# A change to a kernel

A Trainium2 kernel in Tile. Each change is traced through the code before it is run; then its result is given, and at the end why.

## The inputs

From the reference program:

~~~python
kernel_name = 'mk_flamingo_gated_d2_seqx_r4_2cfd16'
~~~

The reference program's inputs, by name, type and shape:

~~~text
x: float32 [4, 512, 512]
ctx_1024: float32 [4, 512, 256]
g_xattn: float32 [2]
g_ffn: float32 [2]
L0_xattn_Wq: float32 [128, 256]
L0_xattn_bq: float32 [128]
L0_xattn_Wk: float32 [128, 256]
L0_xattn_bk: float32 [128]
L0_ffn_Wg: float32 [8, 512, 512]
L0_ffn_Wu: float32 [8, 512, 512]
L0_ffn_Wd: float32 [8, 512, 512]
L0_ffn_Ga: float32 [2, 512, 64]
L0_ffn_Gb: float32 [2, 64, 512]
L0_ffn_Ua: float32 [2, 512, 64]
L0_ffn_Ub: float32 [2, 64, 512]
L0_ffn_Da: float32 [2, 512, 64]
L0_ffn_Db: float32 [2, 64, 512]
L0_ffn_Wr: float32 [512, 8]
L0_ffn_temperature: float32 [1]
L1_xattn_Wq: float32 [512, 512]
L1_xattn_bq: float32 [512]
L1_xattn_Wk: float32 [256, 512]
L1_xattn_bk: float32 [512]
L1_xattn_Wv: float32 [256, 512]
L1_xattn_bv: float32 [512]
L1_xattn_Wkv_dca: float32 [256, 1024]
L1_xattn_bkv_dca: float32 [1024]
L1_xattn_qn_w: float32 [32]
L1_xattn_qn_b: float32 [32]
L1_xattn_kn_w: float32 [32]
L1_xattn_kn_b: float32 [32]
L1_xattn_kn_dca_w: float32 [32]
L1_xattn_kn_dca_b: float32 [32]
L1_xattn_Wo: float32 [512, 512]
L1_xattn_bo: float32 [512]
L1_ffn_rms_weight: float32 [512]
L1_ffn_router_w: float32 [512, 8]
L1_ffn_w_gate: float32 [8, 512, 256]
L1_ffn_w_up: float32 [8, 512, 256]
L1_ffn_w_down: float32 [8, 256, 512]
L1_ffn_sw_gate: float32 [512, 256]
L1_ffn_sw_up: float32 [512, 256]
L1_ffn_sw_down: float32 [256, 512]
~~~

## The kernel

This version passes the check below. Parts that the changes do not touch are left out, as marked.

~~~python
import math
from contextlib import ExitStack
import concourse.bass as bass
import concourse.tile as tile
from concourse import mybir
from concourse.masks import make_identity
from concourse._compat import with_exitstack
FP = mybir.dt.float32
BF = mybir.dt.bfloat16
I32 = mybir.dt.int32
AF = mybir.ActivationFunctionType
ALU = mybir.AluOpType
AX = mybir.AxisListType
PSUM = bass.MemoryType.PSUM
P = 128
B, S, D = 4, 512, 512
NT = B * S // P
NC = D // P
TB = S // P
# ... lines 20 to 22 left out
ZONE_LOW = math.log(GOLDEN_LOWER / (1.0 - GOLDEN_LOWER))
ZONE_HIGH = 2.0**-23
CD = 256
H, HD, DCA = 16, 32, 16
S2 = S - DCA
E1, F1 = 8, 256
SLOTS0 = 5
SLOTS = (2 * B * S + E1 * (P - 1)) // P
# ... lines 31 to 39 stand in the diff
    tc: tile.TileContext,
    x: bass.AP,
    ctx_t: bass.AP,
    dca_t: bass.AP,
    cols: bass.AP,
    rows: bass.AP,
    wq0_t: bass.AP,
    wk0_t: bass.AP,
# ... lines 48 to 69 left out
):
    nc = tc.nc
    const = ctx.enter_context(tc.tile_pool(name="const", bufs=1))
    small = ctx.enter_context(tc.tile_pool(name="small", bufs=4))
    xlnp = tc.alloc_tile_pool(name="xlnp", bufs=2)
    xp = tc.alloc_tile_pool(name="x0", bufs=1)
    x_sb = xp.tile([P, NT, D], FP, tag="x", name="x0_sb")
    phase = []
    def open_psum(name, banks):
        phase[:] = [tc.alloc_tile_pool(name=name, bufs=1, space=PSUM), banks]
    def close_psum():
        phase[0].release()
    def bank(name):
        return phase[0].tile([P, 512], FP, tag="bank", bufs=phase[1], name=name)
    def two_banks(name):
        return phase[0].tile([P, 2, 512], FP, tag="two", bufs=2, name=name)
    open_psum("psum0", 4)
    evacuated = [0]
    def evacuate(dst, src):
        evacuated[0] += 1
        if evacuated[0] % 2:
            nc.scalar.copy(dst, src)
        else:
            nc.vector.tensor_copy(dst, src)
    def load_rows(dst, src):
        nc.sync.dma_start(out=dst, in_=src.rearrange("(c p) f -> p c f", p=P))
    def load_ctx(pool, b):
        t = pool.tile([P, CD // P, S], FP, tag="ctx", name=f"ctx_{b}")
        load_rows(t, ctx_t[b])
        return t
    xT = const.tile([P, NC, B * S], FP, tag="xT", name="xT")
    ident = const.tile([P, P], FP, tag="ident", name="ident")
    make_identity(nc, ident)
    cols_sb = const.tile([P, N_COLS], FP, tag="cols", name="cols_sb")
    gt = const.tile([P, 5], FP, tag="gt", name="gt")
    tg = const.tile([P, 4], FP, tag="tg", name="tg")
# ... lines 106 to 109 left out
    before = const.tile([P, P], BF, tag="before", name="before")
# ... lines 111 to 138 left out
    nc.gpsimd.affine_select(
        before, before, pattern=[[1, P]], compare_op=ALU.is_gt, fill=0.0, base=0, channel_multiplier=-1
    )
    nc.gpsimd.iota(
        lanes, pattern=[[1, P]], base=0, channel_multiplier=0, allow_small_or_imprecise_dtypes=True
    )
    for k, (first, step) in enumerate(((0, 1), (B * S, 1), (-B * S, -1))):
        nc.gpsimd.iota(
            lane[:, k : k + 1],
            pattern=[[0, 1]],
            base=first,
            channel_multiplier=step,
            allow_small_or_imprecise_dtypes=True,
        )
    def rsqrt(src, shape, scale, eps):
        a = small.tile(shape, FP, tag="rs_a", name="rs_a")
        r = small.tile(shape, FP, tag="rs_r", name="rs_r")
        t = small.tile(shape, FP, tag="rs_t", name="rs_t")
        nc.vector.tensor_scalar(a, src, scale, eps, ALU.mult, ALU.add)
        nc.scalar.activation(t, a, AF.Sqrt)
        nc.vector.reciprocal(r, t)
        nc.vector.tensor_tensor(t, r, r, ALU.mult)
        nc.vector.tensor_tensor(t, t, a, ALU.mult)
        nc.vector.tensor_scalar(t, t, -0.5, 1.5, ALU.mult, ALU.add)
        nc.vector.tensor_tensor(r, r, t, ALU.mult)
        return r
    def normed_transposed(b, rms, table=None):
        st = small.tile([P, TB, 6], FP, tag="ln_st", name="ln_st")
        mv = small.tile([P, TB, 2], FP, tag="ln_mv", name="ln_mv")
        for t in range(TB):
            nc.vector.bn_stats(st[:, t, :], x_sb[:, b * TB + t, :])
            nc.vector.bn_aggr(mv[:, t, :], st[:, t, :])
        r = rsqrt(mv[:, :, 1], [P, TB], 1.0, 1e-5)
        if rms:
            ms = small.tile([P, TB], FP, tag="ln_ms", name="ln_ms")
            nc.vector.tensor_tensor(ms, r, r, ALU.mult)
            nc.vector.tensor_tensor(ms, ms, mv[:, :, 1], ALU.mult)
            q = rsqrt(ms, [P, TB], 1.0, 1e-6)
            r2 = small.tile([P, TB], FP, tag="ln_r2", name="ln_r2")
            nc.vector.tensor_tensor(r2, r, q, ALU.mult)
            r = r2
        for t in range(TB):
            i = b * TB + t
            xln = xlnp.tile([P, D], FP, tag="xln", name=f"xln_{i}")
            nc.vector.tensor_scalar(
                xln, x_sb[:, i, :], mv[:, t, 0:1], r[:, t : t + 1], ALU.subtract, ALU.mult
            )
            if table is not None:
                nc.sync.dma_start(out=table[i * P : (i + 1) * P, :D], in_=xln)
            tp = bank(f"xlnT_{i}").rearrange("p (c q) -> p c q", c=NC)
            for c in range(NC):
                nc.tensor.transpose(tp[:, c, :], xln[:, c * P : (c + 1) * P], ident)
            dst = xT[:, :, i * P : (i + 1) * P]
            if rms:
                w = cols_sb[:, C_RMS : C_RMS + NC].unsqueeze(2).to_broadcast([P, NC, P])
                nc.vector.tensor_tensor(dst, tp, w, ALU.mult)
            else:
                evacuate(dst, tp)
    def over_experts(v):
        return v.unsqueeze(2).to_broadcast([P, NT, E0])
    def top_two(pool, v):
        picked = []
        for k in range(2):
            m = pool.tile([P, NT], FP, tag=f"top_m{k}", name=f"top_m{k}")
            nc.vector.tensor_reduce(m, v, AX.X, ALU.max)
            sc = pool.tile([P, NT, E0], FP, tag="top_sc", name="top_sc")
# ... lines 205 to 226 left out
    def places(pool, sel):
# ... lines 228 to 232 left out
        pp = bank("places")[:, :n]
        for w, v, first in ((before, sel, True), (all_ones, run, False)):
            nc.tensor.matmul(
                pp, lhsT=w, rhs=v.rearrange("p i e -> p (i e)"), start=first, stop=not first
# ... lines 237 to 273 left out
    def slot_tiles(sp, tiles, table, total, width, rms):
# ... lines 275 to 284 left out
        def turn(j):
            t = tiles[j]
            tp = bank(f"gotT_{t.name}").rearrange("p (c q) -> p c q", c=NC)
# ... lines 288 to 315 left out
        def turn_mid(j):
            t = tiles[j]
            tp = bank(f"midT_{t.name}")[:, :width].rearrange("p (c q) -> p c q", c=nf)
# ... lines 319 to 322 left out
        def down(j):
            t = tiles[j]
            py = bank(f"y_{t.name}")
            for f in range(nf):
                nc.tensor.matmul(
                    py, lhsT=t.mid_t[:, f, :], rhs=t.down(f), start=(f == 0), stop=(f == nf - 1)
# ... lines 329 to 355 left out
    def load_expert0(e):
        tiles = []
# ... lines 358 to 363 left out
    with tc.tile_pool(name="att0", bufs=2) as wk:
# ... lines 365 to 368 left out
        for b in range(B):
            ctx_sb = ctxs.pop(b)
# ... lines 371 to 373 left out
            for name, w, col in (("q", wq0_sb, C_BQ0), ("k", wk0_sb, C_BK0)):
                pp = bank(f"{name}0p_{b}")
                for c in range(CD // P):
                    nc.tensor.matmul(
                        pp,
                        lhsT=w[:, c, :],
                        rhs=ctx_sb[:, c, :],
                        start=(c == 0),
                        stop=(c == CD // P - 1),
                    )
                t = wk.tile([P, S], FP, tag=name, name=f"{name}0_{b}")
                nc.vector.tensor_scalar(t, pp, cols_sb[:, col : col + 1], None, ALU.add)
                qk.append(t)
            q_t, k_t = qk
            a_t = wk.tile([P, TB, S], FP, tag="a_t", name=f"a_t_{b}")
            for m in range(TB):
                pe = bank(f"e0_{b}_{m}")
                nc.tensor.matmul(
                    pe, lhsT=q_t[:, m * P : (m + 1) * P], rhs=k_t, start=True, stop=True
                )
                nm = small.tile([P, 1], FP, tag="a_nm", name="a_nm")
                nc.vector.tensor_reduce(nm, pe, AX.X, ALU.max, negate=True)
                att = wk.tile([P, S], FP, tag="att", bufs=3, name=f"att_{b}_{m}")
                sm = small.tile([P, 1], FP, tag="a_sm", name="a_sm")
                nc.scalar.activation(att, pe, AF.Exp, bias=nm, accum_out=sm)
                rs = small.tile([P, 1], FP, tag="a_rs", name="a_rs")
                nc.vector.reciprocal(rs, sm)
                nc.vector.tensor_scalar(att, att, rs, None, ALU.mult)
                tp = bank(f"attT_{b}_{m}").rearrange("p (c q) -> p c q", c=TB)
                for c in range(TB):
                    nc.tensor.transpose(tp[:, c, :], att[:, c * P : (c + 1) * P], ident)
                evacuate(a_t[:, :, m * P : (m + 1) * P], tp)
            normed_transposed(b, False)
            for t in range(TB):
                i = b * TB + t
                po = bank(f"xm_{i}")
                for c in range(NC):
                    nc.tensor.matmul(
                        po,
                        lhsT=xT[:, c, i * P : (i + 1) * P],
# ... lines 414 to 417 left out
                nc.vector.scalar_tensor_tensor(
                    x_sb[:, i, :], po, tg[:, 0:1], x_sb[:, i, :], ALU.mult, ALU.add
                )
                nc.sync.dma_start(out=sum0[i * P : (i + 1) * P, :], in_=x_sb[:, i, :])
    att0.close()
    for b in range(B):
        normed_transposed(b, False, table0)
    xp.release()
    att1 = ExitStack()
    wp1 = att1.enter_context(tc.tile_pool(name="wp1", bufs=1))
# ... lines 428 to 437 stand in the diff
        row0 = wk.tile([P, NT, E0], FP, tag="row0", name="row0")
        col0 = wk.tile([P, NT, E0], FP, tag="col0", name="col0")
        idx0 = wk.tile([P, E0, NT], I32, tag="idx0", name="idx0")
        most = wk.tile([P, 1], I32, tag="most", name="most")
        with tc.tile_pool(name="route0", bufs=1) as rp:
            def wide(name):
                return rp.tile([P, NT, E0], FP, tag=name, name=name)
            def thin(name):
                return rp.tile([P, NT], FP, tag=name, name=name)
            def shares(w, name):
                s, rs = thin(f"{name}_s"), thin(f"{name}_r")
                nc.vector.tensor_reduce(s, w, AX.X, ALU.add)
                nc.vector.tensor_scalar(rs, s, 1e-8, None, ALU.max)
                nc.vector.reciprocal(rs, rs)
                nc.vector.tensor_tensor(w, w, over_experts(rs), ALU.mult)
            z = wide("z")
            nc.vector.tensor_scalar(z, router_logits(wr0_sb, "lg0"), rtemp, None, ALU.mult)
            dist = wide("dist")
            nc.scalar.activation(dist, z, AF.Sigmoid)
            nc.vector.tensor_scalar(dist, dist, -GOLDEN_CENTER, None, ALU.add)
            zone, high = wide("zone"), wide("high")
            nc.vector.tensor_scalar(high, dist, -1.0, None, ALU.mult)
            nc.vector.tensor_tensor(dist, dist, high, ALU.max)
            nc.vector.tensor_scalar(zone, z, ZONE_LOW, None, ALU.is_ge)
            nc.vector.tensor_scalar(high, z, ZONE_HIGH, None, ALU.is_le)
            nc.vector.tensor_tensor(zone, zone, high, ALU.mult)
            fb = wide("fb")
            nc.scalar.activation(w0, dist, AF.Exp, scale=-1.0 / 0.1)
            nc.scalar.activation(fb, dist, AF.Exp, scale=-1.0 / 0.3)
            nc.vector.tensor_tensor(w0, w0, zone, ALU.mult)
            none, some = thin("none"), thin("some")
            nc.vector.tensor_reduce(none, w0, AX.X, ALU.add)
# ... lines 470 to 472 left out
            oh1, _, oh2, _ = top_two(rp, dist)
# ... lines 474 to 483 left out
            nc.vector.tensor_scalar(w0, w0, tg[:, 2:3], None, ALU.mult)
            nc.scalar.dma_start(
                out=table0[: B * S, D:].rearrange("(i p) e -> p i e", p=P), in_=w0
# ... lines 487 to 511 left out
        def weights0(pool, e, tiles):
            if e < NL0:
                for w, a_t, bb, name in zip(
                    tiles, (ga_t, ua_t, da_t), (gb, ub, db), ("g", "u", "d")
                ):
                    la = pool.tile([R0, 512], FP, tag="la", bufs=2, name=f"la_{name}_{e}")
                    lb = pool.tile([R0, 512], FP, tag="lb", bufs=2, name=f"lb_{name}_{e}")
                    nc.sync.dma_start(out=la, in_=a_t[e])
                    nc.sync.dma_start(out=lb, in_=bb[e])
                    for c in range(4):
                        pl = bank(f"lora_{name}_{e}_{c}")
# ... lines 523 to 526 left out
            return tiles
        def slots0(pool, e, first, n, name, before_first):
            ready = []
            def weights(a):
                if a == 0:
                    ready.append(before_first())
                wg, wu, wd = ready[0]
                return lambda c: (wg[:, c, :], wu[:, c, :]), lambda f: wd[:, f, :]
            return [
                Slots(
                    f"{name}_{e}_{a}",
                    idx0[:, e, first + a : first + a + 1],
# ... lines 539 to 543 left out
        ahead = {}
        def enter(e):
            mine = ahead.pop(e)
            if e + 1 < E0:
                ahead[e + 1] = weights0(wk, e + 1, load_expert0(e + 1))
# ... lines 549 to 552 left out
        ahead[0] = weights0(wk, 0, first_expert0)
        index0(wk, 1, 0, SLOTS0)
        slot_tiles(
            wk,
            [t for e in range(E0) for t in slots0(wk, e, 0, SLOTS0, "s0", lambda e=e: enter(e))],
            table0,
            sum0,
            F0,
            False,
        )
# ... lines 563 to 576 stand in the diff
            h = width // HD
            s = small.tile([P, NC * H], FP, tag="hn_s", bufs=2, name="hn_s")
            t = t.rearrange("p (h d) -> p h d", d=HD)
            nc.vector.tensor_reduce(s[:n, :h], t, AX.X, ALU.add)
            nc.vector.tensor_scalar(s[:n, :h], s[:n, :h], -1.0 / HD, None, ALU.mult)
            nc.vector.tensor_tensor(
                t, t, s[:n, :h].unsqueeze(2).to_broadcast([n, h, HD]), ALU.add
            )
        def squares(pool, raw, n, var):
            sq = pool.tile([P, D], FP, tag="sq", name="sq")
            nc.scalar.activation(sq[:n], raw, AF.Square)
            nc.vector.tensor_reduce(var, heads(sq[:n]), AX.X, ALU.add)
        def head_scaled(raw, n, r):
            nc.gpsimd.tensor_tensor(
                heads(raw), heads(raw), r.unsqueeze(2).to_broadcast([n, H, HD]), ALU.mult
            )
        def transposed(raw, n, name):
            tp = bank(name).rearrange("p (g q) -> p g q", g=NC)
            for g in range(NC):
                nc.tensor.transpose(tp[:, g, :n], raw[:, g * P : (g + 1) * P], ident[:n, :n])
            return tp
        centred(wq1_sb.rearrange("p c d -> p (c d)"), P, NC * D)
        centred(wk1_sb.rearrange("p c d -> p (c d)"), P, CD // P * D)
        centred(bq_sb, P, D)
        centred(bk_sb, P, D)
        with tc.tile_pool(name="dca", bufs=1) as dp:
            nd = B * DCA
            wd_sb = dp.tile([P, CD // P, 2 * D], FP, tag="wdca", name="wdca_sb")
            yd_sb = dp.tile([P, CD // P, nd], FP, tag="yd", name="yd_sb")
            bd_sb = dp.tile([nd, 2 * D], FP, tag="bd", name="bd_sb")
            load_rows(wd_sb, wkv1)
            load_rows(yd_sb, dca_t)
            nc.sync.dma_start(out=bd_sb, in_=rows[R_DCA : R_DCA + 2 * D].partition_broadcast(nd))
            kd = dp.tile([nd, D], FP, tag="kd", name="kd")
            vd = dp.tile([nd, D], FP, tag="vd", name="vd")
            pd = two_banks("pd")
            for z in range(2):
                for c in range(CD // P):
                    nc.tensor.matmul(
                        pd[:nd, z, :],
                        lhsT=yd_sb[:, c, :],
                        rhs=wd_sb[:, c, z * D : (z + 1) * D],
                        start=(c == 0),
                        stop=(c == CD // P - 1),
                    )
            nc.vector.tensor_tensor(kd, pd[:nd, 0, :], bd_sb[:, 0:D], ALU.add)
            nc.vector.tensor_tensor(vd, pd[:nd, 1, :], bd_sb[:, D : 2 * D], ALU.add)
            centred(kd, nd, D)
            var = dp.tile([nd, H], FP, tag="var", name="var")
            squares(dp, kd, nd, var)
# ... lines 627 to 661 stand in the diff
                index0(wk, e, SLOTS0, NT - SLOTS0)
                slot_tiles(
                    wk,
                    slots0(wk, e, SLOTS0, NT - SLOTS0, "x0", lambda w=w: w),
                    table0,
                    sum0,
                    F0,
                    False,
                )
    ffn0.close()
    xp = ctx.enter_context(tc.tile_pool(name="x1", bufs=1, side="right"))
    x_sb = xp.tile([P, NT, D], FP, tag="x", name="x1_sb")
    for b in range(B):
        nc.sync.dma_start(
            out=x_sb[:, b * TB : (b + 1) * TB, :],
# ... lines 677 to 800 stand in the diff
                nc.vector.tensor_tensor(ed, sd, over_keys(md), ALU.subtract)
                nc.scalar.activation(ed, ed, AF.Exp)
# ... lines 803 to 881 stand in the diff
    for b in range(B):
        normed_transposed(b, True, table1)
    xlnp.release()
    with tc.tile_pool(name="exp1", bufs=1, side="right") as wk:
        wgu = wk.tile([P, E1, NC * 2 * F1], FP, tag="wgu", name="wgu")
        wd = wk.tile([P, E1, F1 // P * D], FP, tag="wd", name="wd")
        idx = wk.tile([P, SLOTS], I32, tag="idx", name="idx")
        owner = wk.tile([P, SLOTS], I32, tag="owner", name="owner")
# ... lines 890 to 892 left out
        for name, src in (("swg", sg1), ("swu", su1), ("swd", sd1)):
            t = shp.tile([P, *((2, 512) if name == "swd" else (4, 256))], FP, tag=name, name=name)
            load_rows(t, src)
            shared.append(t)
# ... lines 897 to 899 left out
        with tc.tile_pool(name="route1", bufs=1) as rp:
# ... lines 901 to 911 left out
            nc.vector.tensor_tensor(p2, m2, m1, ALU.subtract)
            nc.scalar.activation(p2, p2, AF.Exp)
            nc.vector.tensor_scalar(p1, p2, 1.0, None, ALU.add)
            nc.vector.reciprocal(p1, p1)
# ... lines 916 to 919 left out
            nc.vector.tensor_scalar(w1, w1, tg[:, 3:4], None, ALU.mult)
            nc.scalar.dma_start(
                out=table1[: B * S, D:].rearrange("(i p) e -> p i e", p=P), in_=w1
            )
            cnt = rp.tile([P, E1], FP, tag="cnt", name="cnt")
            tiles = rp.tile([P, E1], I32, tag="tiles", name="tiles")
            ends = rp.tile([P, E1], FP, tag="ends", name="ends")
            base = rp.tile([P, E1], FP, tag="base", name="base")
            nc.vector.tensor_scalar(cnt, place[:, NT, :], float(P - 1), None, ALU.add)
            nc.vector.tensor_copy(tiles, cnt)
            nc.vector.tensor_scalar(tiles, tiles, 7, None, ALU.arith_shift_right)
# ... lines 931 to 938 left out
            at = rp.tile([P, NT, E1], FP, tag="at", name="at")
# ... lines 940 to 942 left out
            slot = rp.tile([P, 2, NT], FP, tag="slot", name="slot")
# ... lines 944 to 993 left out
        def shared_down(b, mid):
            for t in range(TB):
                i = b * TB + t
                po = bank(f"po_{i}")
                for f in range(F1 // P):
                    nc.tensor.matmul(
                        po,
# ... lines 1001 to 1005 left out
                nc.vector.scalar_tensor_tensor(
                    x_sb[:, i, :], po, tg[:, 3:4], x_sb[:, i, :], ALU.mult, ALU.add
                )
                nc.sync.dma_start(out=out[i * P : (i + 1) * P, :], in_=x_sb[:, i, :])
        mids = []
        for b in range(B):
            mids.append(shared_up(b))
            if b > 0:
                shared_down(b - 1, mids[b - 1])
        shared_down(B - 1, mids[-1])
        shp.release()
        def slots1(pool, j):
# ... lines 1018 to 1025 left out
            def scale(w):
                t = pool.tile([P, E1 + 1], FP, tag="wt", bufs=4, name=f"wt_{j}")
                nc.vector.tensor_tensor(t[:, :E1], w, owners[:, j, :], ALU.mult)
                nc.vector.tensor_reduce(t[:, E1:], t[:, :E1], AX.X, ALU.add)
                return t[:, E1:]
            return Slots(f"s1_{j}", idx[:, j : j + 1], weights, scale)
        with tc.tile_pool(name="slots1", bufs=1) as sp:
            slot_tiles(sp, [slots1(sp, j) for j in range(SLOTS)], table1, out, F1, True)
    close_psum()
def kernel(**inputs):
    import numpy as np
    import concourse.bacc as bacc
    from concourse.bass_utils import run_bass_kernel_spmd
    f = {k: np.asarray(v) for k, v in inputs.items()}
    a0, m0, a1, m1 = "L0_xattn_", "L0_ffn_", "L1_xattn_", "L1_ffn_"
    def swapped(v):
        return np.ascontiguousarray(np.swapaxes(v, -1, -2))
    ctx_t = swapped(f["ctx_1024"])
    cols = [f[a0 + "bq"], f[a0 + "bk"]]
    cols += [
        np.tile(f[a1 + n], P // HD)
# ... lines 1047 to 1055 stand in the diff
        "x": f["x"],
        "ctx_t": ctx_t,
        "dca_t": np.ascontiguousarray(
            ctx_t[:, :, S2:].transpose(1, 0, 2).reshape(CD, B * DCA)
        ),
        "cols": np.ascontiguousarray(np.stack(cols, axis=1)),
        "rows": np.concatenate(rows),
        "wq0_t": swapped(f[a0 + "Wq"]),
# ... lines 1064 to 1074 left out
        "wq1": f[a1 + "Wq"],
        "wk1": wkv[:, :, 0].reshape(CD, D),
        "wv1": wkv[:, :, 1].reshape(CD, D),
        "wkv1": f[a1 + "Wkv_dca"],
        "wo1": f[a1 + "Wo"],
        "wr1": f[m1 + "router_w"],
        "wgu1": np.stack(
            [f[m1 + n].reshape(E1, NC, P, F1) for n in ("w_gate", "w_up")], axis=3
        ).transpose(0, 2, 1, 3, 4).reshape(E1, P, NC * 2 * F1),
        "wd1": f[m1 + "w_down"].reshape(E1, F1 // P, P, D).transpose(0, 2, 1, 3).reshape(E1, P, F1 // P * D),
# ... lines 1085 to 1090 left out
    for name, a in arrays.items():
        a = np.ascontiguousarray(a)
        in_map[f"in_{name}"] = a
        args.append(
            nc.dram_tensor(f"in_{name}", a.shape, mybir.dt.from_np(a.dtype), kind="ExternalInput").ap()
        )
    args.append(nc.dram_tensor("out", (ROWS, D), FP, kind="ExternalOutput").ap())
# ... lines 1098 to 1100 left out
    return r.results[0]["out"][: B * S].reshape(B, S, D)
~~~

## The check

Each version is built for the chip and then run in the instruction-level simulator with its race detector on. The run must end, and the outputs must be finite and agree with the reference within bounds. A version can fail by a data race, a semaphore race, a deadlock, NaN or inf, wrong values, a read of memory that it has not written, or a refusal by the build. The simulator fills memory that was never written with NaN and refuses most reads of bytes that still belong to an earlier tile. Tile gives a tile its slot at its first write; tiles of one tag take their slots in the order in which the code first writes them, while other ready work may be reordered; a deadlock over slots is found when the kernel is built. The race detector takes semaphore waits and drains, with what follows from them, as order. Queue order serves between TensorE's matmuls and transposes, except in the row-tile case below; on another engine it does not order a compute instruction's write after an earlier compute instruction's read, whatever the distance. It also counts as data races, when nothing orders them, two engines on one PSUM bank and 32-partition quadrant, reads included; two matmuls from different row tiles of one tiling mode into one bank and quadrant; and two Pool instructions in which different Q7 cores both read or both write the same 16 partitions, the cores being counted from each operand's start partition. A wait on an engine's compute instruction covers its earlier compute instructions. Most reads of SBUF or PSUM bytes last written under another tensor's name are refused, padding included.

## Change 1, to the kernel above

~~~diff
--- before.py
+++ after.py
@@ -31,9 +31,10 @@
 ROWS = B * S + P
 WIDE = D + E1
 C_BQ0, C_BK0, C_QW, C_QB, C_KW, C_KB, C_DW, C_DB, C_RMS = range(9)
-N_COLS = C_RMS + NC
-R_BQ, R_BK, R_BV, R_BO, R_DCA, R_G = 0, D, 2 * D, 3 * D, 4 * D, 6 * D
-N_ROWS = 6 * D + 5
+C_BV = C_RMS + NC
+N_COLS = C_BV + NC
+R_BQ, R_BK, R_BO, R_DCA, R_G = 0, D, 2 * D, 3 * D, 5 * D
+N_ROWS = 5 * D + 5
 @with_exitstack
 def kernel_body(
     ctx: ExitStack,
@@ -428,10 +429,10 @@
     wq1_sb = wp1.tile([P, NC, D], FP, tag="wq1", name="wq1_sb")
     wk1_sb = wp1.tile([P, CD // P, D], FP, tag="wk1", name="wk1_sb")
     wv1_sb = wp1.tile([P, CD // P, D], FP, tag="wv1", name="wv1_sb")
-    rows_sb = wp1.tile([P, 4 * D], FP, tag="rows", name="rows_sb")
-    kd_bd = wp1.tile([P, B, NC, 4 * DCA + 4], FP, tag="kd_bd", name="kd_bd")
-    vd_bd = wp1.tile([P, B, NC, 4 * DCA], FP, tag="vd_bd", name="vd_bd")
-    qcols = wp1.tile([P, 2], FP, tag="qcols", name="qcols")
+    rows_sb = wp1.tile([P, 3 * D], FP, tag="rows", name="rows_sb")
+    kd_bd = wp1.tile([P, B, NC, 4 * DCA], FP, tag="kd_bd", name="kd_bd")
+    vd_bd = wp1.tile([P, B, D], FP, tag="vd_bd", name="vd_bd")
+    qcols = wp1.tile([P, 4], FP, tag="qcols", name="qcols")
     ones = wp1.tile([P, HD], FP, tag="ones", name="ones")
     with tc.tile_pool(name="exp0", bufs=1) as wk:
         w0 = wk.tile([P, NT, E0], FP, tag="w0", name="w0")
@@ -563,14 +564,18 @@
         load_rows(wq1_sb, wq1)
         load_rows(wk1_sb, wk1)
         load_rows(wv1_sb, wv1)
-        nc.sync.dma_start(out=rows_sb, in_=rows[0 : 4 * D].partition_broadcast(P))
+        nc.sync.dma_start(out=rows_sb, in_=rows[0 : 3 * D].partition_broadcast(P))
         bq_sb = rows_sb[:, R_BQ : R_BQ + D]
         bk_sb = rows_sb[:, R_BK : R_BK + D]
-        bv_sb = rows_sb[:, R_BV : R_BV + D]
         bo_sb = rows_sb[:, R_BO : R_BO + D]
         nc.gpsimd.memset(ones, 1.0)
         nc.vector.tensor_scalar(bo_sb, bo_sb, tg[:, 1:2], None, ALU.mult)
-        nc.vector.tensor_scalar(qcols, cols_sb[:, C_QW : C_QB + 1], HD**-0.5, None, ALU.mult)
+        nc.vector.tensor_scalar(
+            qcols[:, 2:4], cols_sb[:, C_QW : C_QB + 1], HD**-0.5, None, ALU.mult
+        )
+        nc.vector.tensor_scalar(
+            qcols[:, 0:2], qcols[:, 2:4], cols_sb[:, C_KW : C_KW + 1], None, ALU.mult
+        )
         def heads(t):
             return t.rearrange("p (h d) -> p h d", d=HD)
         def centred(t, n, width):
@@ -627,35 +632,45 @@
             r = rsqrt(var, [nd, H], 1.0 / HD, 1e-6)
             head_scaled(kd, nd, r)
             nc.gpsimd.memset(kd_bd, 0.0)
-            nc.gpsimd.memset(vd_bd, 0.0)
-            bw = dp.tile([P, 1], FP, tag="bw", name="bw")
-            nc.vector.tensor_tensor(
-                bw, cols_sb[:, C_KB : C_KB + 1], cols_sb[:, C_KW : C_KW + 1], ALU.subtract
-            )
-            nc.vector.tensor_scalar(bw, bw, 1.0 / HD, None, ALU.mult)
-            for name, raw, dst in (("kdT", kd, kd_bd), ("vdT", vd, vd_bd)):
-                tp = transposed(raw, nd, name)[:, :, :nd].rearrange("p g (b k) -> p b g k", k=DCA)
-                for j in range(4):
-                    rs = slice(j * HD, (j + 1) * HD)
-                    for b in range(B):
-                        to = dst[rs, b, :, j * DCA : (j + 1) * DCA]
-                        if dst is kd_bd:
-                            nc.vector.tensor_scalar(
-                                to,
-                                tp[rs, b],
-                                cols_sb[rs, C_DW : C_DW + 1],
-                                cols_sb[rs, C_DB : C_DB + 1],
-                                ALU.mult,
-                                ALU.add,
-                            )
-                        else:
-                            nc.vector.tensor_copy(to, tp[rs, b])
+            tp = transposed(kd, nd, "kdT")[:, :, :nd].rearrange("p g (b k) -> p b g k", k=DCA)
             for j in range(4):
                 rs = slice(j * HD, (j + 1) * HD)
                 for b in range(B):
-                    nc.vector.tensor_copy(
-                        kd_bd[rs, b, :, 4 * DCA + j], bw[rs].to_broadcast([HD, NC])
+                    nc.vector.tensor_scalar(
+                        kd_bd[rs, b, :, j * DCA : (j + 1) * DCA],
+                        tp[rs, b],
+                        cols_sb[rs, C_DW : C_DW + 1],
+                        cols_sb[rs, C_DB : C_DB + 1],
+                        ALU.mult,
+                        ALU.add,
                     )
+            pick = dp.tile([nd, B, P], FP, tag="pick", name="pick")
+            nc.gpsimd.memset(pick, 1.0)
+            nc.gpsimd.affine_select(
+                pick.rearrange("p b q -> p (b q)"),
+                pick.rearrange("p b q -> p (b q)"),
+                pattern=[[-DCA, B], [0, P // DCA], [-1, DCA]],
+                compare_op=ALU.is_equal,
+                fill=0.0,
+                base=0,
+                channel_multiplier=1,
+            )
+            own_head = dp.tile([P, D], FP, tag="own_head", name="own_head")
+            nc.gpsimd.memset(own_head, 1.0)
+            for sign, first in ((1, 0), (-1, DCA - 1)):
+                nc.gpsimd.affine_select(
+                    own_head,
+                    own_head,
+                    pattern=[[0, NC // 2], [-64 * sign, 2], [-DCA * sign, 4], [0, HD]],
+                    compare_op=ALU.is_ge,
+                    fill=0.0,
+                    base=first,
+                    channel_multiplier=sign,
+                )
+            for b in range(B):
+                pp = bank(f"vd_{b}")
+                nc.tensor.matmul(pp, lhsT=pick[:, b, :], rhs=vd, start=True, stop=True)
+                nc.vector.tensor_tensor(vd_bd[:, b, :], pp, own_head, ALU.mult)
         with tc.If(nc.values_load(most[0:1, 0:1], min_val=0, max_val=B * S) > SLOTS0 * P):
             for e in range(E0):
                 w = weights0(wk, e, load_expert0(e))
@@ -677,124 +692,110 @@
             in_=sum0[b * S : (b + 1) * S, :].rearrange("(t p) d -> p t d", p=P),
         )
     close_psum()
-    open_psum("psum1", 2)
+    open_psum("psum1", 3)
     with tc.tile_pool(name="att1", bufs=1) as wk:
         wo1_sb = wk.tile([P, NC, D], FP, tag="wo1", name="wo1_sb")
         load_rows(wo1_sb, wo1)
-        def four_scores(name, keys_out, n, lhs, rhs):
-            tiles = [two_banks(f"{name}_{p}") for p in range(2)]
-            for j in range(4):
-                rs = slice(j * HD, (j + 1) * HD)
-                nc.tensor.matmul(
-                    tiles[j // 2][:keys_out, j % 2, :n],
-                    lhsT=lhs(rs),
-                    rhs=rhs(rs),
-                    start=True,
-                    stop=True,
-                )
-            return tiles
+        class Batch:
+            pass
+        batches = []
         for b in range(B):
-            ctx_sb = load_ctx(wk, b)
-            normed_transposed(b, False)
-            q_t = xT[:, :, b * S : (b + 1) * S]
-            k_t = wk.tile([P, NC, S], FP, tag="k_t", name=f"k_t_{b}")
-            k1_t = wk.tile([P, NC, S], FP, tag="k1_t", bufs=2, name=f"k1_t_{b}")
-            v = wk.tile([P, TB, D], FP, tag="v", bufs=2, name=f"v_{b}")
-            pd_t = wk.tile([P, 2, S], FP, tag="pd_t", bufs=2, name=f"pd_t_{b}")
-            vw = wk.tile([P, 2, D], FP, tag="vw", name=f"vw_{b}")
-            var = small.tile([P, TB, H], FP, tag="hn_v", name=f"kvar_{b}")
+            t = Batch()
+            t.q_t = xT[:, :, b * S : (b + 1) * S]
+            t.nm = {}
+            batches.append(t)
+        batches[0].ctx = load_ctx(wk, 0)
+        def projections(b):
+            it = batches[b]
+            ctx_sb = it.ctx
+            it.k1_t = wk.tile([P, NC, S], FP, tag="k1_t", bufs=2, name=f"k1_t_{b}")
+            it.v = wk.tile([P, TB, D], FP, tag="v", bufs=2, name=f"v_{b}")
+            var = small.tile([P, TB * H + TB], FP, tag="hn_v", bufs=2, name=f"var_{b}")
+            hv = var[:, : TB * H].rearrange("p (t h) -> p t h", h=H)
+            tv = var[:, TB * H :]
+            st = small.tile([P, TB, 6], FP, tag="ln_st", name="ln_st")
+            mv = small.tile([P, TB, 2], FP, tag="ln_mv", name="ln_mv")
+            for t in range(TB):
+                nc.vector.bn_stats(st[:, t, :], x_sb[:, b * TB + t, :])
+                nc.vector.bn_aggr(mv[:, t, :], st[:, t, :])
+            nc.vector.tensor_scalar(tv, mv[:, :, 1], float(HD), HD * (1e-5 - 1e-6), ALU.mult, ALU.add)
+            def product(name, w, n, lhs):
+                pp = bank(name)
+                for c in range(n):
+                    nc.tensor.matmul(
+                        pp, lhsT=lhs(c), rhs=w[:, c, :], start=(c == 0), stop=(c == n - 1)
+                    )
+                return pp
             raws = []
             for t in range(TB):
-                pk, pv = bank(f"k_{b}_{t}"), bank(f"v_{b}_{t}")
-                for pp, w in ((pk, wk1_sb), (pv, wv1_sb)):
-                    for c in range(CD // P):
-                        nc.tensor.matmul(
-                            pp,
-                            lhsT=ctx_sb[:, c, t * P : (t + 1) * P],
-                            rhs=w[:, c, :],
-                            start=(c == 0),
-                            stop=(c == CD // P - 1),
-                        )
+                ts = slice(t * P, (t + 1) * P)
+                pk = product(f"k_{b}_{t}", wk1_sb, CD // P, lambda c: ctx_sb[:, c, ts])
                 raw = wk.tile([P, D], FP, tag="raw", bufs=4, name=f"kraw_{b}_{t}")
                 nc.vector.tensor_tensor(raw, pk, bk_sb, ALU.add)
-                nc.vector.tensor_tensor(v[:, t, :], pv, bv_sb, ALU.add)
-                squares(wk, raw, P, var[:, t, :])
+                squares(wk, raw, P, hv[:, t, :])
                 raws.append(raw)
-            r = rsqrt(var, [P, TB, H], 1.0 / HD, 1e-6)
-            for t, raw in enumerate(raws):
-                head_scaled(raw, P, r[:, t, :])
-                tp = transposed(raw, P, f"kT_{b}_{t}")
-                ts = slice(t * P, (t + 1) * P)
+                if t % 2:
+                    yield
+            r = rsqrt(var, [P, TB * H + TB], 1.0 / HD, 1e-6)
+            rh = r[:, : TB * H].rearrange("p (t h) -> p t h", h=H)
+            rt = r[:, TB * H :]
+            for half in ((0, 1), (2, 3)):
+                for t in half:
+                    head_scaled(raws[t], P, rh[:, t, :])
+                    ts = slice(t * P, (t + 1) * P)
+                    pv = product(f"v_{b}_{t}", wv1_sb, CD // P, lambda c: ctx_sb[:, c, ts])
+                    nc.scalar.copy(it.v[:, t, :], pv)
+                yield
+                if half[0] and b + 1 < B:
+                    batches[b + 1].ctx = load_ctx(wk, b + 1)
+                for t in half:
+                    tp = transposed(raws[t], P, f"kT_{b}_{t}")
+                    nc.scalar.activation(
+                        it.k1_t[:, :, t * P : (t + 1) * P], tp, AF.Copy, bias=1.0
+                    )
+                yield
+            for t in range(TB):
+                i = b * TB + t
+                xln = xlnp.tile([P, D], FP, tag="xln", name=f"xln_{i}")
                 nc.vector.tensor_scalar(
-                    k_t[:, :, ts],
-                    tp,
-                    cols_sb[:, C_KW : C_KW + 1],
-                    cols_sb[:, C_KB : C_KB + 1],
-                    ALU.mult,
-                    ALU.add,
-                )
-                nc.scalar.activation(k1_t[:, :, ts], tp, AF.Copy, bias=1.0)
-            var = small.tile([P, TB, H], FP, tag="hn_v", name=f"qvar_{b}")
+                    xln, x_sb[:, i, :], mv[:, t, 0:1], rt[:, t : t + 1], ALU.subtract, ALU.mult
+                )
+                tp = transposed(xln, P, f"xlnT_{i}")
+                nc.scalar.copy(it.q_t[:, :, t * P : (t + 1) * P], tp)
+                if t % 2:
+                    yield
+            var = small.tile([P, TB, H], FP, tag="hn_v", bufs=2, name=f"qvar_{b}")
             raws = []
             for t in range(TB):
-                i = b * TB + t
-                pq = bank(f"q_{i}")
-                for c in range(NC):
-                    nc.tensor.matmul(
-                        pq,
-                        lhsT=xT[:, c, i * P : (i + 1) * P],
-                        rhs=wq1_sb[:, c, :],
-                        start=(c == 0),
-                        stop=(c == NC - 1),
-                    )
+                ts = slice(t * P, (t + 1) * P)
+                pq = product(f"q_{b}_{t}", wq1_sb, NC, lambda c: it.q_t[:, c, ts])
                 raw = wk.tile([P, D], FP, tag="raw", bufs=4, name=f"qraw_{b}_{t}")
                 nc.vector.tensor_tensor(raw, pq, bq_sb, ALU.add)
                 squares(wk, raw, P, var[:, t, :])
                 raws.append(raw)
+                yield
             r = rsqrt(var, [P, TB, H], 1.0 / HD, 1e-6)
-            for t, raw in enumerate(raws):
-                head_scaled(raw, P, r[:, t, :])
-                tp = transposed(raw, P, f"qT_{b}_{t}")
-                nc.scalar.activation(
-                    q_t[:, :, t * P : (t + 1) * P],
-                    tp,
-                    AF.Identity,
-                    scale=qcols[:, 0:1],
-                    bias=qcols[:, 1:2],
-                )
-            for g in range(NC):
-                pw = bank(f"vw_{b}_{g}")
-                rs = slice(g % 2 * 64, g % 2 * 64 + 64)
-                nc.tensor.matmul(
-                    pw[rs], lhsT=vd_bd[:, b, g, :], rhs=wo1_sb[:, g, :], start=True, stop=True
-                )
-                evacuate(vw[rs, g // 2, :], pw[rs])
-            for t in range(TB):
-                ts = slice(t * P, (t + 1) * P)
-                nm = small.tile([P, H], FP, tag="s_nm", name=f"nm_{b}_{t}")
-                for g in range(NC):
-                    tiles = four_scores(
-                        f"m_{b}_{t}_{g}",
-                        P,
-                        S2,
-                        lambda rs, g=g, ts=ts: q_t[rs, g, ts],
-                        lambda rs, g=g: k_t[rs, g, :S2],
+            eds, qs = [], []
+            def turned(t):
+                head_scaled(raws[t], P, r[:, t, :])
+                tp = transposed(raws[t], P, f"qT_{b}_{t}")
+                q = wk.tile([P, NC, P], FP, tag="q", bufs=2, name=f"qd_{b}_{t}")
+                for dst, k in ((it.q_t[:, :, t * P : (t + 1) * P], 0), (q, 2)):
+                    nc.scalar.activation(
+                        dst, tp, AF.Identity, scale=qcols[:, k : k + 1], bias=qcols[:, k + 1 : k + 2]
                     )
-                    for p, sc in enumerate(tiles):
-                        h = g * 4 + p * 2
-                        nc.vector.tensor_reduce(
-                            nm[:, h : h + 2], sc[:, :, :S2], AX.X, ALU.max, negate=True
-                        )
-                w = 4 * DCA + 4
+                qs.append(q)
+            def last_keys(t):
+                w = 4 * DCA
                 pd = bank(f"d_{b}_{t}")[:, : NC * w].rearrange("p (g w) -> p g w", w=w)
                 for g in range(NC):
                     nc.tensor.matmul(
-                        pd[:, g, :], lhsT=q_t[:, g, ts], rhs=kd_bd[:, b, g, :], start=True, stop=True
+                        pd[:, g, :], lhsT=qs[t][:, g, :], rhs=kd_bd[:, b, g, :], start=True, stop=True
                     )
-                sd = pd[:, :, : 4 * DCA].rearrange("p g (j k) -> p g j k", k=DCA)
+                sd = pd.rearrange("p g (j k) -> p g j k", k=DCA)
                 md = small.tile([P, NC, 4], FP, tag="d_m", name="d_m")
                 rd = small.tile([P, NC, 4], FP, tag="d_r", name="d_r")
-                ed = wk.tile([P, NC, 4, DCA], FP, tag="ed", bufs=2, name=f"ed_{b}_{t}")
+                ed = wk.tile([P, NC, 4, DCA], FP, tag="ed", bufs=4, name=f"ed_{b}_{t}")
                 def over_keys(s):
                     return s.unsqueeze(3).to_broadcast([P, NC, 4, DCA])
                 nc.vector.tensor_reduce(md, sd, AX.X, ALU.max)
@@ -803,79 +804,180 @@
                 nc.vector.tensor_reduce(rd, ed, AX.X, ALU.add)
                 nc.vector.reciprocal(rd, rd)
                 nc.gpsimd.tensor_tensor(ed, ed, over_keys(rd), ALU.mult)
-                al = small.tile([P, H], FP, tag="s_al", name=f"al_{b}_{t}")
-                nc.vector.scalar_tensor_tensor(
-                    al.rearrange("p (g j) -> p g j", j=4),
-                    nm.rearrange("p (g j) -> p g j", j=4),
-                    1.0 / HD,
-                    pd[:, :, 4 * DCA :],
-                    ALU.mult,
-                    ALU.add,
-                )
-                wide = wk.tile([P, D], FP, tag="wide", name=f"wide_{b}_{t}")
-                nc.gpsimd.tensor_copy(heads(wide), al.unsqueeze(2).to_broadcast([P, H, HD]))
-                tp = transposed(wide, P, f"alT_{b}_{t}")
-                nc.vector.scalar_tensor_tensor(
-                    q_t[:, :, ts],
-                    q_t[:, :, ts],
-                    cols_sb[:, C_KW : C_KW + 1],
-                    tp,
-                    ALU.mult,
-                    ALU.add,
-                )
-                ef = ed.rearrange("p g j k -> p (g j k)")
+                eds.append(ed)
+            for t in range(0, TB, 2):
+                for what in (turned, last_keys):
+                    what(t)
+                    what(t + 1)
+                    yield
+            it.pd_t = wk.tile([P, 2, S], FP, tag="pd_t", name=f"pd_t_{b}")
+            for t in range(TB):
+                ef = eds[t].rearrange("p g j k -> p (g j k)")
                 tp = bank(f"edT_{b}_{t}")[:, : 2 * P].rearrange("p (z q) -> p z q", z=2)
                 for z in range(2):
                     nc.tensor.transpose(tp[:, z, :], ef[:, z * P : (z + 1) * P], ident)
-                evacuate(pd_t[:, :, ts], tp)
+                nc.scalar.copy(it.pd_t[:, :, t * P : (t + 1) * P], tp)
+            yield
+        def maxima(b, g, t, heads_of):
+            it = batches[b]
+            if t == 0 and heads_of[0] == 0:
+                it.nm[g] = small.tile([P, TB, 4], FP, tag="s_nm", name=f"nm_{b}_{g}")
+            for j in heads_of:
+                rs = slice(j * HD, (j + 1) * HD)
+                pm = bank(f"m_{b}_{g}_{t}_{j}")
+                nc.tensor.matmul(
+                    pm[:, :S2],
+                    lhsT=it.q_t[rs, g, t * P : (t + 1) * P],
+                    rhs=it.k1_t[rs, g, :S2],
+                    start=True,
+                    stop=True,
+                )
+                nc.vector.tensor_reduce(
+                    it.nm[g][:, t, j : j + 1], pm[:, :S2], AX.X, ALU.max, negate=True
+                )
+        def shifted(b, g):
+            it = batches[b]
+            wide = wk.tile([P, TB, 4, HD], FP, tag="wide", name=f"wide_{b}_{g}")
+            nc.gpsimd.tensor_copy(wide, it.nm[g].unsqueeze(3).to_broadcast([P, TB, 4, HD]))
+            tp = bank(f"nmT_{b}_{g}").rearrange("p (t q) -> p t q", t=TB)
+            for t in range(TB):
+                nc.tensor.transpose(tp[:, t, :], wide[:, t].rearrange("p j d -> p (j d)"), ident)
+            q = it.q_t[:, g, :]
+            nc.vector.scalar_tensor_tensor(
+                q, tp.rearrange("p t q -> p (t q)"), 1.0 / HD, q, ALU.mult, ALU.add
+            )
+        def keys_of(c):
+            return P if c < TB - 1 else P - DCA
+        def exponents(b, g, c):
+            it, n = batches[b], keys_of(c)
+            sc = phase[0].tile([P, 4, S], FP, tag="sc", name=f"sc_{b}_{g}_{c}")
+            for j in range(4):
+                rs = slice(j * HD, (j + 1) * HD)
+                nc.tensor.matmul(
+                    sc[:n, j, :],
+                    lhsT=it.k1_t[rs, g, c * P : c * P + n],
+                    rhs=it.q_t[rs, g, :],
+                    start=True,
+                    stop=True,
+                )
+            it.pt = wk.tile([P, 4, S], FP, tag="pt", bufs=2, name=f"pt_{b}_{g}_{c}")
+            nc.scalar.activation(it.pt[:n], sc[:n], AF.Exp)
+            if c == 0:
+                it.pt0 = it.pt
+            elif c == 1:
+                it.acc = wk.tile([P, 4, S], FP, tag="acc", name=f"acc_{b}_{g}")
+                nc.gpsimd.tensor_tensor(it.acc, it.pt0, it.pt, ALU.add)
+            else:
+                nc.gpsimd.tensor_tensor(it.acc[:n], it.acc[:n], it.pt[:n], ALU.add)
+            return it.pt
+        def weighted(b, g, c, pt):
+            it, n = batches[b], keys_of(c)
+            if c == 0:
+                it.po = phase[0].tile([P, S], FP, tag="o", name=f"o_{b}_{g}")
+            for j in range(4):
+                h = g * 4 + j
+                nc.tensor.matmul(
+                    it.po[j * HD : (j + 1) * HD, :],
+                    lhsT=it.v[:n, c, h * HD : (h + 1) * HD],
+                    rhs=pt[:n, j, :],
+                    start=(c == 0),
+                    stop=(c == TB - 1),
+                )
+            if c == TB - 1:
+                nc.scalar.copy(it.q_t[:, g, :], it.po)
+        def normalized(b, g, acc):
+            it = batches[b]
+            q = it.q_t[:, g, :]
+            ps = bank(f"s_{b}_{g}")
+            for j in range(4):
+                nc.tensor.matmul(
+                    ps[j * HD : (j + 1) * HD, :], lhsT=ones, rhs=acc[:, j, :], start=True, stop=True
+                )
+            rs = wk.tile([P, S], FP, tag="rs", name=f"rs_{b}_{g}")
+            nc.scalar.copy(rs, ps)
+            nc.vector.reciprocal(rs, rs)
+            nc.vector.tensor_tensor(q, q, rs, ALU.mult)
+            rows_of = slice(g % 2 * 64, g % 2 * 64 + 64)
+            pv = bank(f"dv_{b}_{g}")
+            nc.tensor.matmul(
+                pv,
+                lhsT=vd_bd[rows_of, b, g * P : (g + 1) * P],
+                rhs=it.pd_t[rows_of, g // 2, :],
+                start=True,
+                stop=True,
+            )
+            nc.vector.scalar_tensor_tensor(
+                q, pv, cols_sb[:, C_BV + g : C_BV + g + 1], q, ALU.add, ALU.add
+            )
+        def output(b, t):
+            it = batches[b]
+            i = b * TB + t
+            py = bank(f"y_{i}")
             for g in range(NC):
-                po = phase[0].tile([P, S], FP, tag="o", name=f"o_{b}_{g}")
-                ps = phase[0].tile([P, S], FP, tag="sum", name=f"s_{b}_{g}")
-                for c in range(TB):
-                    n = P if c < TB - 1 else P - DCA
-                    tiles = four_scores(
-                        f"sc_{b}_{g}_{c}",
-                        n,
-                        S,
-                        lambda rs, g=g, c=c, n=n: k1_t[rs, g, c * P : c * P + n],
-                        lambda rs, g=g: q_t[rs, g, :],
-                    )
-                    pts = []
-                    for p, sc in enumerate(tiles):
-                        pt = wk.tile([P, 2, S], FP, tag="pt", bufs=4, name=f"pt_{b}_{g}_{c}_{p}")
-                        nc.scalar.activation(pt[:n], sc[:n], AF.Exp)
-                        pts.append(pt)
-                    for dst, w in ((po, None), (ps, ones)):
-                        for j in range(4):
-                            h = g * 4 + j
-                            nc.tensor.matmul(
-                                dst[j * HD : (j + 1) * HD, :],
-                                lhsT=v[:n, c, h * HD : (h + 1) * HD] if w is None else w[:n],
-                                rhs=pts[j // 2][:n, j % 2, :],
-                                start=(c == 0),
-                                stop=(c == TB - 1),
-                            )
-                rs = wk.tile([P, S], FP, tag="rs", name=f"rs_{b}_{g}")
-                nc.scalar.copy(rs, ps)
-                nc.scalar.copy(q_t[:, g, :], po)
-                nc.vector.reciprocal(rs, rs)
-                nc.gpsimd.tensor_tensor(q_t[:, g, :], q_t[:, g, :], rs, ALU.mult)
-            for t in range(TB):
-                i = b * TB + t
-                ts = slice(t * P, (t + 1) * P)
-                py = bank(f"y_{i}")
-                for g in range(NC):
-                    nc.tensor.matmul(
-                        py, lhsT=q_t[:, g, ts], rhs=wo1_sb[:, g, :], start=(g == 0), stop=False
-                    )
-                for z in range(2):
-                    nc.tensor.matmul(
-                        py, lhsT=pd_t[:, z, ts], rhs=vw[:, z, :], start=False, stop=(z == 1)
-                    )
-                nc.vector.scalar_tensor_tensor(
-                    x_sb[:, i, :], py, tg[:, 1:2], x_sb[:, i, :], ALU.mult, ALU.add
-                )
-                nc.gpsimd.tensor_tensor(x_sb[:, i, :], x_sb[:, i, :], bo_sb, ALU.add)
+                nc.tensor.matmul(
+                    py,
+                    lhsT=it.q_t[:, g, t * P : (t + 1) * P],
+                    rhs=wo1_sb[:, g, :],
+                    start=(g == 0),
+                    stop=(g == NC - 1),
+                )
+            nc.vector.scalar_tensor_tensor(
+                x_sb[:, i, :], py, tg[:, 1:2], x_sb[:, i, :], ALU.mult, ALU.add
+            )
+            nc.gpsimd.tensor_tensor(x_sb[:, i, :], x_sb[:, i, :], bo_sb, ALU.add)
+        with tc.manual_schedule(engines={mybir.EngineType.PE}):
+            per = NC * TB
+            ahead = 5
+            slots = [(b, g, c) for b in range(B) for g in range(NC) for c in range(TB)]
+            steps = {b: projections(b) for b in range(B)}
+            due_at = [17, 16, 15, 15, 14, 13, 13, 12, 11, 10, 9, 8, 7, 6, 6, 5, -2]
+            pending = []
+            def step(b):
+                next(steps[b], None)
+            def look_ahead(n, heads_of):
+                if n < len(slots):
+                    b, g, t = slots[n]
+                    maxima(b, g, t, heads_of)
+                    if t == TB - 1 and heads_of[-1] == 3:
+                        pending.append((n - ahead + 1, lambda: shifted(b, g)))
+            for _ in steps[0]:
+                pass
+            for n in range(ahead):
+                look_ahead(n, (0, 1))
+                look_ahead(n, (2, 3))
+                if pending:
+                    pending.pop()[1]()
+            before_that = None
+            for n in range(len(slots) + per):
+                if n < len(slots):
+                    now = slots[n]
+                    pt = exponents(*now)
+                else:
+                    now = None
+                look_ahead(n + ahead, (0, 1))
+                if before_that is not None:
+                    weighted(*before_that)
+                look_ahead(n + ahead, (2, 3))
+                due = [p for p in pending if p[0] <= n]
+                pending = [p for p in pending if p[0] > n]
+                for _, call in due:
+                    call()
+                for b in range(1, B):
+                    for k in due_at:
+                        if n == max(per * b - k, 0):
+                            step(b)
+                if now is not None:
+                    b, g, c = now
+                    before_that = (b, g, c, pt)
+                    if c == TB - 1:
+                        acc = batches[b].acc
+                        pending.append((n + 1, lambda b=b, g=g, acc=acc: normalized(b, g, acc)))
+                        if g == NC - 1:
+                            for t in range(TB):
+                                pending.append((n + 3 + t, lambda b=b, t=t: output(b, t)))
+                else:
+                    before_that = None
+            assert not pending
     att1.close()
     close_psum()
     open_psum("psum2", 4)
@@ -1047,9 +1149,10 @@
         for n in ("qn_w", "qn_b", "kn_w", "kn_b", "kn_dca_w", "kn_dca_b")
     ]
     cols += list(f[m1 + "rms_weight"].reshape(NC, P))
+    bkv = np.concatenate([f[a1 + "bk"], f[a1 + "bv"]]).reshape(H, 2, HD)
+    cols += list(bkv[:, 1].reshape(NC, P))
     wkv = np.concatenate([f[a1 + "Wk"], f[a1 + "Wv"]], axis=1).reshape(CD, H, 2, HD)
-    bkv = np.concatenate([f[a1 + "bk"], f[a1 + "bv"]]).reshape(H, 2, HD)
-    rows = [f[a1 + "bq"], bkv[:, 0].reshape(D), bkv[:, 1].reshape(D)]
+    rows = [f[a1 + "bq"], bkv[:, 0].reshape(D)]
     rows += [f[a1 + "bo"], f[a1 + "bkv_dca"]]
     rows += [f["g_xattn"], f["g_ffn"], f[m0 + "temperature"]]
     arrays = {
~~~

### Trace

1. The hunks, in order.
 - Constants: `C_BV` added, `R_BV` dropped, `R_BO`, `R_DCA`, `R_G` moved down by D.
 - `wp1`: `rows_sb` 3D wide, `kd_bd` last dim 64, `vd_bd` [P,B,D], `qcols` four columns.
 - Loads: rows 0:3D; `qcols[:,2:4]`, then `qcols[:,0:2]`.
 - DCA: `vd_bd` built from `pick`, `own_head` and four matmuls in psum0.
 - Attention 1: psum1 has 3 `bank`, a 4-bank `sc` and one `o`; `projections` becomes a generator, and PE is placed under `manual_schedule`.
 - Host: the value bias becomes columns.

2. Host layout. The columns before RMS number 8, RMS takes 8..11, `C_BV` = 12..15. The list appends `bkv[:, 1].reshape(NC, P)` right after RMS, so it matches. The rows are bq, bk, bo, bkv_dca (2D), then 5 scalars: offsets 0, D, 2D, 3D, 5D. `N_ROWS = 5 * D + 5` matches. The line that loads `tg` is left out.

3. `pick`: the value is p - 16b - k over 4*8*16 = 512 elements, kept at zero, so pick[p,b,q] = 1 for p = 16b + q%16. The matmul gives out[q] = vd[16b + q%16]. `own_head` has 2*2*4*32 = 512 elements; column g*128 + j*32 + d keeps partitions 64(g%2)+16j to that plus 15 (bases 0 and 15). `ef` column g*64+j*16+k transposes to z = g//2, row 64(g%2)+16j+k. `normalized` reads `vd_bd[rows_of, b, g*P:...]` and `it.pd_t[rows_of, g // 2, :]`: the same rows. Every byte of `vd_bd` is written by the product with `own_head`, so the removed memset leaves no hole.

4. Does dropping the key bias change the result? q·kb is the same for all non-DCA keys and cancels in the softmax. `qcols[:,0:2]` carries kw for both scale and bias. DCA scores use `qs` with columns 2:4, without kw, against `kd_bd`, which has its own weight and bias. The value bias leaves `v` and returns as `C_BV + g` after division by the sum; the weights sum to one. It closes.

5. Shift: `k1_t` = khat + 1, khat sums to zero per head. `maxima` takes the maximum of q'·k1; adding -m/32 to each of 32 dims gives q'·k1 - m. `wide[:, t]` transposes to partition j*32+d, the row layout of `q_t`. The exponents stay at or below about zero. The token norm: `tv` = 32·var + 32(9e-6); `rsqrt` with 1/32 and 1e-6 gives var + 1e-5, as intended.

6. PSUM space: 3 + 4 + 1 = 8 banks; `two` is not first written in psum1. In `exponents`, row tile j writes only `sc[:n, j, :]`, a bank of its own. `maxima` gives each head its own tile. `weighted` has K = 128 or 112 and column tiles into four quadrants of `o`. The `dv` product (64 rows) is one matmul in its own tile. A slot changes row tile only after a reader has released it, and that reader's wait orders the earlier matmul. No bank conflict follows.

7. Generator count: yields are 2 + 4 + 2 + 4 + 4 + 1 = 17, and `due_at` has 17 entries. For batch b, step 15 (`turned(2)`, `turned(3)`) runs at n = 16b-6. `look_ahead(16b)` runs at n = 16b-5, before step 16, which is only `last_keys`. Queries and all keys therefore exist. Step 17 writes `pd_t` at 16b+2; `normalized(b,0)` reads it at 16b+4. Batch 1: steps 1 and 2 both fall at n = 0, and nothing is lost.

8. `shifted`: slot 4G+3 is examined at n = 4G-2, due at 4G-1; `exponents` of slot 4G comes at 4G. Before the loop, n = 3 pushes and pops (0,0) at once. Slot 7 is seen at n = 2 and shifted at 3, used at 4. The last slot, 63, is seen at 58 and due at 59. Late binding? `b, g` are locals of each `look_ahead` call, and `pending` is the enclosing variable, so its rebinding is visible.

9. Slots in written order, for a deadlock with PE fixed.
 - `pt` (2): pt(n) needs pt(n-2), whose `weighted` ran in iteration n-1 and whose add was issued at c = 1 or earlier.
 - `sc` (1): needs only exp(n-1).
 - `acc` (1): next written at iteration n+2 after c = 3 at n; `normalized` reads it at n+1.
 - `o`: copied at n+1, rewritten at n+2.
 - `k1_t`, `v` (2): batch 2 first written at n = 17; batch 0 last read at 15 and 16.
 - `pd_t` (1): rewritten at 16b+2, last read at 16b.
 - `ctx`: the next load follows the last `pv`. It also precedes batch b+1's first step (16b-13 against 16b-1).
 - `raw` (4): key raws are last read at step 6, query raws start at step 9. `q` (2) and `ed` (4) alternate within limits.
 - `bank`: each tile is consumed before the next function asks for more; at most two or three are live.
 Written order is feasible, so no cycle shows.

10. Is a query overwritten early? `weighted` with c = 3 copies `po` into `q_t[:, g, :]` at n+1, after the scores of c = 3 at n. Its maxima and shift are long done. `normalized` is in `due`, after `weighted`. `output` starts at n+3, after the last g's `normalized`. At the end slot 63 gives `normalized` at 64 and outputs at 66..69, below 80, so `assert not pending` holds.

11. Partial rows: at c = 3 n = 112; `acc[:n]` is updated and rows 112..127 keep three sums. `pt[:n]` and `sc[:n]` are read only where written. Pool operands all start at partition 0, so no two Q7 cores meet on one block.

12. SBUF in attention 1, bytes: `xT` 32768, `x1` 32768, `wp1` 34976, `xln` 4096, and the pool 96256 (wo1 8192, ctx 4096, k1_t 16384, v 16384, raw 8192, sq 2048, q 4096, ed 4096, pd_t 4096, wide 2048, pt 16384, acc 8192, rs 2048). That is 200864. The Trainium skill's SBUF page puts the usable room at about 208 KiB, 212992. Remaining: 12128. `small` needs about 6.4 KB (rs tags 3*4*288 = 3456, the rest about 3 KB), the visible const tiles besides `xT` about 0.9 KB. It fits by roughly 4 to 5 KB, not counting the few const lines that are left out. In the DCA phase growth is 4096 for two tiles plus about 1.8 KB; that total cannot be formed.

13. Operands: Pool touches only SBUF. The PSUM readers are ACT and Vector, each vector op with one PSUM tensor. PSUM writes are fp32. `affine_select` with three or four pattern dims over a flat 512 access is new, and the Trainium skill does not say whether its form is accepted; the counts agree.

14. Weighing: no certain fault was met. The residual risks are a build refusal (space, `affine_select` form) and the fixed PE order. The riskiest access is `maxima` on batch b at n = 16b-5, closed by the two 6s in `due_at`, which finish `turned(3)` one iteration earlier. The forecast is a pass.

Verdict before the run: it passes the check (chance of passing: 77 in 100).

### Result

The version passed the check. It also gave the right result on a Trainium2 chip.

## Why change 1 passed

A near version deadlocked:

~~~text
DeadlockException: Deadlock detected!
Tile ctx_3_8483 (needed by I-8484, InstDMACopy from kernel.py::96) is waiting for a slot of tag 'ctx' of pool 'att1' (bufs=1); all of that tag's slots are held by ctx_2_7816.
Tile xln_10_8635 (needed by I-8636, InstTensorScalarPtr from kernel.py::761) is waiting for a slot of tag 'xln' of pool 'xlnp' (bufs=2); all of that tag's slots are held by xln_8_8571, xln_9_8579.
Tile v_2_8289 (needed by I-8410, InstTensorCopy from kernel.py::746) is waiting for a slot of tag 'v' of pool 'att1' (bufs=2); all of that tag's slots are held by v_0_7308, v_1_7691.
[cut]
~~~

From that version to this one (the hunks that bear on the fault; 3 others are left out):

~~~diff
--- before.py
+++ after.py
@@ -740,20 +740,19 @@
             rh = r[:, : TB * H].rearrange("p (t h) -> p t h", h=H)
             rt = r[:, TB * H :]
-            for t in range(TB):
-                ts = slice(t * P, (t + 1) * P)
-                head_scaled(raws[t], P, rh[:, t, :])
-                pv = product(f"v_{b}_{t}", wv1_sb, CD // P, lambda c: ctx_sb[:, c, ts])
-                nc.scalar.copy(it.v[:, t, :], pv)
-                if t % 2:
-                    yield
-            if b + 1 < B:
-                batches[b + 1].ctx = load_ctx(wk, b + 1)
-            for t in range(TB):
-                tp = transposed(raws[t], P, f"kT_{b}_{t}")
-                nc.scalar.activation(
-                    it.k1_t[:, :, t * P : (t + 1) * P], tp, AF.Copy, bias=1.0
-                )
-                if t % 2:
-                    yield
+            for half in ((0, 1), (2, 3)):
+                for t in half:
+                    head_scaled(raws[t], P, rh[:, t, :])
+                    ts = slice(t * P, (t + 1) * P)
+                    pv = product(f"v_{b}_{t}", wv1_sb, CD // P, lambda c: ctx_sb[:, c, ts])
+                    nc.scalar.copy(it.v[:, t, :], pv)
+                yield
+                if half[0] and b + 1 < B:
+                    batches[b + 1].ctx = load_ctx(wk, b + 1)
+                for t in half:
+                    tp = transposed(raws[t], P, f"kT_{b}_{t}")
+                    nc.scalar.activation(
+                        it.k1_t[:, :, t * P : (t + 1) * P], tp, AF.Copy, bias=1.0
+                    )
+                yield
             for t in range(TB):
                 i = b * TB + t
@@ -932,6 +931,5 @@
             slots = [(b, g, c) for b in range(B) for g in range(NC) for c in range(TB)]
             steps = {b: projections(b) for b in range(B)}
-            n_steps = 16
-            lead = ahead + n_steps
+            due_at = [17, 16, 15, 15, 14, 13, 13, 12, 11, 10, 9, 8, 7, 6, 6, 5, -2]
             pending = []
             def step(b):
@@ -966,7 +964,6 @@
                     call()
                 for b in range(1, B):
-                    if per * b - lead <= n < per * b - ahead or n == per * b + 2:
-                        step(b)
-                        if n < lead - per:
+                    for k in due_at:
+                        if n == max(per * b - k, 0):
                             step(b)
                 if now is not None:
~~~

The new schedule could most easily have broken on the two `v` slots. PE runs in written order under `tc.manual_schedule(engines={mybir.EngineType.PE})`. `v_0` is last read by `weighted(0, 3, 3)` in iteration 16.

The near version started batch 2 at n = 32 - 21 = 11. Its third step, which first writes `v_2`, therefore fell at n = 13. The copy into `v_2` waited for `v_0`, while each unfinished copy held a `bank` tile. The value products at n = 13 and 14 need four such tiles and psum1 has three. PE therefore likely stops at the fourth, at n = 14, and never reaches the read at 16 that frees `v_0`.

The message prints `v_2_8289` waiting on `v_0_7308, v_1_7691`. The waits of `ctx_3` and `xln_10` are likely consequences; the bank wait is not in the printed part.

In the passing version the third entry of `due_at` is 15, so `v_2` is first written at n = 17, after that read. For batch 3 the write is at 33 and the last read of `v_1` at 32. The split into halves lets keys and values follow in pairs in the shortened window, and step 15 still finishes the queries in time; step 16 is only `last_keys`. The deciding rule is a slot freed only by a PE read later in the fixed order; it comes from the code and the message.

The trace in hindsight. The forecast was right. Step 9 decided it: "batch 2 first written at n = 17; batch 0 last read at 15 and 16" recounts correctly and is the exact margin the near version lacked. One false detail in step 9: "whose add was issued at c = 1 or earlier". The adds run at c = 1, 2 and 3; only the c = 0 tile waits until c = 1. What holds is that the add for pt(n-2) is issued by iteration n-1, so the slot conclusion stands.

Step 12 rested on left-out const lines, and step 13 left the `affine_select` form open. The result settles both doubts, and also the fixed PE order.

To carry over. When work is interleaved ahead under a fixed PE order, compare for each rotating tag the iteration of the new tile's first write with that of the old tile's last PE read, and count the PSUM tiles held while that write waits.
